# A change to a kernel

A Trainium2 kernel in Tile. Each change is traced through the code before it is run; then its result is given, and at the end why.

## The inputs

The reference program's inputs, by name, type and shape:

~~~text
L0_attn_x: float32 [16, 256, 256]
L0_attn_wq_codes: float32 [256, 2048]
L0_attn_wq_scales: float32 [8, 2048]
L0_attn_bq: float32 [2048]
L0_attn_wk_codes: float32 [256, 2048]
L0_attn_wk_scales: float32 [8, 2048]
L0_attn_bk: float32 [2048]
L0_attn_wv_codes: float32 [256, 2048]
L0_attn_wv_scales: float32 [8, 2048]
L0_attn_bv: float32 [2048]
L0_attn_wo_codes: float32 [2048, 256]
L0_attn_wo_scales: float32 [64, 256]
L0_attn_bo: float32 [256]
L0_ffn_gate_weight: float32 [64, 256]
L0_ffn_Wg: float32 [64, 176, 256]
L0_ffn_Wu: float32 [64, 176, 256]
L0_ffn_Wd: float32 [64, 256, 176]
L0_ffn_Sg: float32 [352, 256]
L0_ffn_Su: float32 [352, 256]
L0_ffn_Sd: float32 [256, 352]
~~~

## The kernel

This version passes the check below.

~~~python
import math
from contextlib import ExitStack
import concourse.bass as bass
import concourse.tile as tile
from concourse import mybir
from concourse._compat import with_exitstack
from concourse.masks import make_identity, make_upper_triangular
F32 = mybir.dt.float32
F32R = mybir.dt.float32r
I32 = mybir.dt.int32
U32 = mybir.dt.uint32
AF = mybir.ActivationFunctionType
ALU = mybir.AluOpType
AX = mybir.AxisListType
PSUM = bass.MemoryType.PSUM
P = 128
B, S, D = 16, 256, 256
NH, HD = 16, 128
FEAT = NH * HD
T = B * S
NC = T // P
DC = D // P
QB = 32
HPG = 4
NPC = NH // HPG
E, M, CAP, K = 64, 176, 96, 6
NG, TG, GS = 8, 3, 8
MH = M // 2
MS = 352
EPS = 1e-5
SC = 1.0 / math.sqrt(HD)
FLOOR = -87.3
EG = 4
CG = 4
MS_CH = [(0, 128), (128, 128), (256, 96)]
RW = D + 16
ME, MW = D + 1, D + 1 + K
EWB = 5
NY = 3
EY = 44
SG0 = NC // CG // 2
LOW = 0xFFF
BARRIER = (2, 2, 0, 1, 2, 3, 2, 1)
MANT = 0x7FFFFF
@with_exitstack
def block_kernel(ctx, tc, x, wq, sq, wk, sk, wv, sv, wo, so, bqk, bv, bo, gateT, wg, wu, wd, sgT, suT, sdT, out):
    nc = tc.nc
    x_v = x.rearrange("(c p) d -> p c d", p=P)
    out_v = out.rearrange("(c p) d -> p c d", p=P)
    dram = ctx.enter_context(tc.tile_pool(name="dram", bufs=1, space=bass.MemoryType.DRAM))
    h_d = dram.tile([T, D], F32, name="h_d")
    hT_d = dram.tile([P, NC // CG, DC, CG * P], F32, name="hT_d")
    ovT_d = dram.tile([E, T], F32, name="ovT_d")
    buf_d = dram.tile([E * CAP, RW], F32, name="buf_d")
    y_ds = [dram.tile([T, D], F32, name=f"y{i}_d") for i in range(NY)]
    keep = ctx.enter_context(tc.tile_pool(name="keep", bufs=1))
    xs = keep.tile([P, NC, D], F32, name="xs")
    lastt = keep.tile([P, E], F32, name="lastt")
    ident = keep.tile([P, P], F32, name="ident")
    eps_t = keep.tile([P, 1], F32, name="eps_t")
    nc.vector.memset(eps_t, EPS)
    make_identity(nc, ident)
    def layer_stats(pool, src, n, tag, out):
        st = pool.tile([P, n, 6], F32, tag=f"{tag}st", name=f"{tag}st")
        mv = pool.tile([P, n, 2], F32, tag=f"{tag}mv", name=f"{tag}mv")
        for c in range(n):
            nc.vector.bn_stats(st[:, c, :], src[:, c, :])
            nc.vector.bn_aggr(mv[:, c, :], st[:, c, :])
            if c == 1 and n > 2:
                yield
        sd = pool.tile([P, n], F32, tag=f"{tag}sd", name=f"{tag}sd")
        rs = pool.tile([P, n], F32, tag=f"{tag}rs", name=f"{tag}rs")
        nc.scalar.activation(sd, mv[:, :, 1], AF.Sqrt, bias=eps_t)
        nc.vector.reciprocal(rs, sd)
        out[:] = mv, rs
        yield
    def attention(split):
        wt = F32R if split else F32
        nm_ = "a" if split else "b"
        ph1, ph0 = ExitStack(), ExitStack()
        rc = ph0.enter_context(tc.tile_pool(name="rc" + nm_, bufs=1, side="right"))
        psm = ph0.enter_context(tc.tile_pool(name="psm" + nm_, bufs=2, side="right", space=PSUM, reuse_waits="tile"))
        rt = None
        wp = ph1.enter_context(tc.tile_pool(name="wp" + nm_, bufs=1))
        cp = ph1.enter_context(tc.tile_pool(name="cp" + nm_, bufs=1))
        at = ph1.enter_context(tc.tile_pool(name="at" + nm_, bufs=2))
        ps = ph1.enter_context(tc.tile_pool(name="ps" + nm_, bufs=2, space=PSUM))
        tri0 = rc.tile([P, P], F32, name="tri0")
        make_upper_triangular(nc, tri0, diag=False)
        tri = rc.tile([P, P], F32R, name="tri")
        nc.vector.tensor_copy(tri, tri0)
        ones = rc.tile([P, P], F32R, name="ones")
        nc.vector.tensor_scalar(ones, tri0, 0.0, 1.0, ALU.mult, ALU.add)
        iota = rc.tile([P, E], F32, name="iota")
        nc.gpsimd.iota(iota, [[1, E]], base=0, channel_multiplier=0, allow_small_or_imprecise_dtypes=True)
        base = rc.tile([P, E], F32, name="base")
        nc.gpsimd.iota(base, [[CAP, E]], base=1, channel_multiplier=0, allow_small_or_imprecise_dtypes=True)
        tokid = rc.tile([P, NC], F32, name="tokid")
        nc.gpsimd.iota(tokid, [[P, NC]], base=0, channel_multiplier=1, allow_small_or_imprecise_dtypes=True)
        toki = rc.tile([P, NC], I32, name="toki")
        nc.gpsimd.iota(toki, [[P, NC]], base=0, channel_multiplier=1)
        far = rc.tile([P, 1], F32, name="far")
        nc.gpsimd.iota(far, [[0, 1]], base=8192, channel_multiplier=8192, allow_small_or_imprecise_dtypes=True)
        nc.vector.memset(lastt, 0.0)
        run = rc.tile([P, E], F32, name="run")
        nc.vector.memset(run, 0.0)
        stage = ExitStack()
        wk2 = stage.enter_context(tc.tile_pool(name="wk2" + nm_, bufs=2, side="right"))
        NR = HPG * P // QB
        under = wk2.tile([NR, HPG * P], F32, tag="sb", name="under", bufs=2)
        nc.gpsimd.iota(under, [[1, HPG * P]], base=0, channel_multiplier=-QB, allow_small_or_imprecise_dtypes=True)
        sel = wk2.tile([NR, HPG, P], wt, name="sel", bufs=1)
        from0 = wk2.tile([NR, HPG * P], F32, tag="scale", name="from0", bufs=4)
        nc.vector.tensor_scalar(from0, under, 0.0, None, ALU.is_ge)
        nc.vector.scalar_tensor_tensor(
            sel.rearrange("r k p -> r (k p)"), under, float(QB), from0, ALU.is_lt, ALU.mult
        )
        zero = cp.tile([P, 256], F32, name="zero")
        empty = cp.tile([CAP, RW], F32, name="empty")
        nc.gpsimd.memset(empty[:, D:RW], 0.0)
        nc.gpsimd.iota(empty[:, D : D + 1].bitcast(I32), [[0, 1]], base=T, channel_multiplier=1)
        nc.gpsimd.memset(empty[:, ME : ME + K], -1.0)
        FW = HPG * HD
        views = {
            "wq": (wq.rearrange("(c p) f -> p c f", p=P), sq),
            "wk": (wk.rearrange("(c p) f -> p c f", p=P), sk),
            "wv": (wv.rearrange("(c p) f -> p c f", p=P), sv),
            "wo": (wo.rearrange("(h p) d -> p h d", p=P), so),
        }
        ws, fetched = {}, {}
        def piece_of(nm, j):
            codes, scales = views[nm]
            if nm == "wo":
                return codes[:, j * HPG : (j + 1) * HPG, :], scales[j * NR : (j + 1) * NR, :]
            return codes[:, :, j * FW : (j + 1) * FW], scales[:, j * FW : (j + 1) * FW]
        def fetch(nm, j):
            codes, scales = piece_of(nm, j)
            a, f = codes.shape[1] // 2, codes.shape[2]
            s = wk2.tile([NR, FW], F32, tag="scale", name=f"s{nm}{j}", bufs=4)[0 : scales.shape[0], 0:f]
            nc.sync.dma_start(s, scales)
            cs = []
            for i in range(2):
                c = wk2.tile([P, a, f], F32, tag="codes", name=f"c{nm}{j}_{i}", bufs=7)
                nc.sync.dma_start(c, codes[:, i * a : (i + 1) * a, :])
                cs.append(c.rearrange("p a f -> p (a f)"))
            fetched[nm, j] = cs, s
        def make_piece(nm, j, on_path):
            n, f = (HPG, D) if nm == "wo" else (DC, FW)
            ws[nm, j] = wp.tile([P, n, f], wt, tag=f"{nm}{j}", name=f"{nm}{j}")
            w = ws[nm, j].rearrange("p a f -> p (a f)")
            cs, s = fetched.pop((nm, j))
            r = s.shape[0]
            if split:
                sr = wk2.tile([NR, FW], F32R, tag="sr", name=f"sr{nm}{j}", bufs=1)[0:r, 0:f]
                nc.scalar.copy(sr, s)
                s = sr
            for i in range(2):
                half = slice(i * FW, (i + 1) * FW)
                pb = psm.tile([P, FW], F32, tag="misc", name=f"sp{nm}{j}_{i}")
                for k in range(n // 2):
                    nc.tensor.matmul(
                        pb[:, k * f : (k + 1) * f], lhsT=sel[0:r, i * (n // 2) + k, :], rhs=s, start=True, stop=True
                    )
                if on_path:
                    nc.vector.tensor_mul(w[:, half], cs[i], pb)
                else:
                    sb = wk2.tile([P, FW], F32, tag="sb", name=f"sb{nm}{j}_{i}", bufs=2)
                    nc.scalar.copy(sb, pb)
                    nc.gpsimd.tensor_mul(w[:, half], cs[i], sb)
        with tc.manual_schedule(engines={mybir.EngineType.SP}):
            nc.sync.dma_start(xs[:, 0:2, :], x_v[:, 0:2, :])
            first = ["wq", "wk", "wv"]
            for nm in first:
                fetch(nm, 0)
            bqk_t = cp.tile([P, NH, 2], F32, name="bqk_t")
            nc.scalar.dma_start(bqk_t, bqk)
            bv_t = cp.tile([P, NH], F32, name="bv_t")
            nc.scalar.dma_start(bv_t, bv)
            later = [(HPG * (j - 1) + i, nm, j) for j in range(1, NPC) for i, nm in enumerate(("wv", "wq", "wk"))]
            later += [(HPG * (NPC - 1) + j, "wo", j) for j in range(NPC)]
            for n, (_, nm, j) in enumerate(later):
                fetch(nm, j)
                if n == 2:
                    nc.sync.dma_start(xs[:, 2:8, :], x_v[:, 2:8, :])
            for c in range(8, NC, 8):
                nc.sync.dma_start(xs[:, c : c + 8, :], x_v[:, c : c + 8, :])
            bo_t = rc.tile([P, D], F32, name="bo_t")
            nc.sync.dma_start(bo_t, bo.partition_broadcast(P))
            gate_t = rc.tile([P, DC, E], F32, name="gate_t")
            last_in = nc.sync.dma_start(gate_t, gateT.rearrange("(c p) e -> p c e", p=P))
        if split:
            bits = cp.tile([P, FW], I32, name="bits")
            nc.vector.memset(bits, 0)
            sc_bits = cp.tile([P, 4, P], I32, name="sc_bits")
            with tc.issue_after(last_in.ins):
                for i, sv_ in enumerate((sq, sk, sv, so)):
                    nc.sync.dma_start(
                        sc_bits[:, i, :].bitcast(F32), sv_.rearrange("a b -> (a b)").rearrange("(p f) -> p f", p=P)
                    )
        def parts_of(pool, shape, tag, name, bufs):
            if not split:
                return [pool.tile(shape, F32, tag=tag, name=name, bufs=bufs)]
            return [pool.tile(shape, F32R, tag=f"{tag}{i}", name=f"{name}_{i}", bufs=bufs) for i in range(2)]
        def clear_slots():
            with tc.issue_after(marks[-1].ins):
                nc.vector.memset(empty[:, 0:D], 0.0)
            nc.sync.dma_start(buf_d.rearrange("(e c) d -> c e d", c=CAP), empty.unsqueeze(1).to_broadcast([CAP, E, RW]))
        def clear_sums(i):
            with tc.issue_after(marks[-1].ins):
                nc.vector.memset(zero, 0.0)
            r0 = 0 if i else SG0 * CG * P
            n = (T - r0) // P
            nc.sync.dma_start(
                y_ds[i][r0:T].rearrange("(p r) d -> p r d", p=P), zero.unsqueeze(1).to_broadcast([P, n, D])
            )
        in_mv = cp.tile([P, NC, 2], F32, name="in_mv")
        in_rs = cp.tile([P, NC], F32, name="in_rs")
        in_done = [0]
        def in_stats(c0, n, finish=True):
            for c in range(c0, c0 + n):
                st = at.tile([P, 6], F32, tag="inst", name=f"inst{c}")
                nc.vector.bn_stats(st, xs[:, c, :])
                nc.vector.bn_aggr(in_mv[:, c, :], st)
            if finish:
                done = slice(in_done[0], c0 + n)
                in_done[0] = c0 + n
                nc.scalar.activation(in_rs[:, done], in_mv[:, done, 1], AF.Sqrt, bias=eps_t)
                nc.vector.reciprocal(in_rs[:, done], in_rs[:, done])
        xnT = {}
        def norm_in(b):
            xn = at.tile([P, 2, D], F32, tag="xn", name=f"xn{b}")
            for c in range(2):
                n = 2 * b + c
                nc.vector.tensor_scalar(
                    xn[:, c, :], xs[:, n, :], in_mv[:, n, 0:1], in_rs[:, n : n + 1], ALU.subtract, ALU.mult
                )
            pt = psm.tile([P, DC, S], F32, tag="misc", name=f"xnp{b}")
            for dc in range(DC):
                for c in range(2):
                    nc.tensor.transpose(pt[:, dc, c * P : (c + 1) * P], xn[:, c, dc * P : (dc + 1) * P], ident)
            xnT[b] = parts_of(at, [P, DC, S], "xnT", f"xnT{b}", 2)
            nc.scalar.copy(xnT[b][0], pt)
            if split:
                nc.vector.tensor_tensor(xnT[b][1], pt, xnT[b][0].bitcast(F32), ALU.subtract)
        vs = {}
        def project_v(b, j, c):
            if c == 0:
                vs[b, j] = at.tile([P, 2, FW], F32, tag="v", name=f"v{b}_{j}", bufs=2)
            pv = psm.tile([P, FW], F32, tag="misc", name=f"pv{b}_{j}_{c}")
            terms = [(x, dc) for dc in range(DC) for x in xnT[b]]
            for i, (x, dc) in enumerate(terms):
                nc.tensor.matmul(
                    pv, lhsT=x[:, dc, c * P : (c + 1) * P], rhs=ws["wv", j][:, dc, :],
                    start=i == 0, stop=i == len(terms) - 1,
                )
            nc.scalar.copy(vs[b, j][:, c, :], pv)
        qks, pexp, pT, oT = {}, {}, {}, {}
        marks = []
        def project_qk(b, h):
            j, o = h // HPG, (h % HPG) * HD
            pq = ps.tile([P, 2, S], F32, tag="qk", name=f"pq{b}_{h}")
            for m, w in enumerate((ws["wq", j], ws["wk", j])):
                terms = [(x, dc) for dc in range(DC) for x in xnT[b]]
                for i, (x, dc) in enumerate(terms):
                    nc.tensor.matmul(
                        pq[:, m, :], lhsT=w[:, dc, o : o + HD], rhs=x[:, dc, :],
                        start=i == 0, stop=i == len(terms) - 1,
                    )
            qk = at.tile([P, 2, S], F32, tag="qk", name=f"qk{b}_{h}", bufs=3)
            marks[0:] = [nc.vector.tensor_tensor(qk, pq, bqk_t[:, h, :].unsqueeze(2).to_broadcast([P, 2, S]), ALU.add)]
            qks[b, h] = qk
        def scores(b, h):
            qk = qks.pop((b, h))
            sc = ps.tile([P, 2, S], F32, tag="sc", name=f"sc{b}_{h}")
            for c in range(2):
                nc.tensor.matmul(sc[:, c, :], lhsT=qk[:, 0, c * P : (c + 1) * P], rhs=qk[:, 1, :], start=True, stop=True)
            nm = at.tile([P, 2], F32, tag="nm", name=f"nm{b}_{h}")
            nc.vector.tensor_reduce(nm, sc, AX.X, ALU.max, negate=True)
            nms = at.tile([P, 2], F32, tag="nms", name=f"nms{b}_{h}")
            nc.vector.tensor_scalar_mul(nms, nm, SC)
            pe = at.tile([P, 2, S], F32, tag="pe", name=f"pe{b}_{h}", bufs=3)
            ssum = at.tile([P, 2], F32, tag="ssum", name=f"ssum{b}_{h}")
            for c in range(2):
                nc.scalar.activation(
                    pe[:, c, :], sc[:, c, :], AF.Exp, bias=nms[:, c : c + 1], scale=SC, accum_out=ssum[:, c : c + 1]
                )
            rs = at.tile([P, 2], F32, tag="rsum", name=f"rsum{b}_{h}")
            nc.vector.reciprocal(rs, ssum)
            for c in range(2):
                nc.vector.tensor_scalar_mul(pe[:, c, :], pe[:, c, :], rs[:, c : c + 1])
            pexp[b, h] = pe
        def turn(b, h):
            pe = pexp.pop((b, h))
            pt = ps.tile([P, 2, S], F32, tag="pt", name=f"pt{b}_{h}", bufs=1)
            for kc in range(2):
                for c in range(2):
                    nc.tensor.transpose(pt[:, kc, c * P : (c + 1) * P], pe[:, c, kc * P : (kc + 1) * P], ident)
            pT[b, h] = at.tile([P, 2, S], F32, tag="pT", name=f"pT{b}_{h}")
            nc.scalar.copy(pT[b, h], pt)
        def weigh(b, h):
            if h == 0:
                oT[b] = parts_of(at, [P, NH, S], "oT", f"oT{b}", 1)
            t = pT.pop((b, h))
            v, o = vs[b, h // HPG], (h % HPG) * HD
            po = ps.tile([P, S], F32, tag="o", name=f"po{b}_{h}", bufs=1)
            for kc in range(2):
                nc.tensor.matmul(po, lhsT=v[:, kc, o : o + HD], rhs=t[:, kc, :], start=kc == 0, stop=kc == 1)
            nc.vector.tensor_scalar_add(oT[b][0][:, h, :], po, bv_t[:, h : h + 1])
            if split:
                nc.vector.scalar_tensor_tensor(
                    oT[b][1][:, h, :], po, bv_t[:, h : h + 1], oT[b][0][:, h, :].bitcast(F32), ALU.add, ALU.subtract
                )
        att = {}
        def project_out(b):
            g = b // 2
            if b % 2 == 0:
                att[g] = rt.tile([P, CG, D], F32, tag="att", name=f"att{g}", bufs=1)
            o = oT.pop(b)
            for c in range(2):
                pp = psm.tile([P, D], F32, tag="misc", name=f"pp{b}_{c}")
                terms = [(x, h) for h in range(NH) for x in o]
                for i, (x, h) in enumerate(terms):
                    nc.tensor.matmul(
                        pp, lhsT=x[:, h, c * P : (c + 1) * P], rhs=ws["wo", h // HPG][:, h % HPG, :],
                        start=i == 0, stop=i == len(terms) - 1,
                    )
                nc.vector.tensor_tensor(att[g][:, (b % 2) * 2 + c, :], pp, bo_t, ALU.add)
        def last_tokens():
            pl = psm.tile([E, P], F32, tag="misc", name="lastp")
            nc.tensor.transpose(pl, lastt, ident)
            lf = rt.tile([E, 1], F32, name="lf")
            nc.vector.tensor_reduce(lf, pl, AX.X, ALU.max)
            li = rt.tile([E, 1], I32, name="li")
            nc.vector.tensor_copy(li, lf)
            hl = rt.tile([E, D], F32, name="hl")
            nc.gpsimd.indirect_dma_start(
                out=hl, out_offset=None, in_=h_d[:, :],
                in_offset=bass.IndirectOffsetOnAxis(ap=li[:, 0:1], axis=0),
                bounds_check=T - 1, oob_is_err=False,
            )
            hls.append(hl)
        hls = []
        def put_last():
            ins = nc.gpsimd.dma_start(buf_d.rearrange("(e c) d -> e c d", c=CAP)[:, CAP - 1, 0:D], hls[0])
            tc.declare_no_dep(ins.ins, group="scatter" + nm_, reason="the scatters fill no last slot")
            tc.add_to_no_dep_group("scatter" + nm_, ins.ins)
        def route(c0, n):
            g, c1 = c0 // CG, c0 % CG
            final = c0 + n == NC
            mid = c0 + n <= NC - CG
            fine = c0 + n <= NC - 2 * CG
            def halves():
                for c in range(0, n, 2):
                    yield range(c, c + 2)
            def tile_of(*shape, dt=F32, tag, bufs=1):
                t = rt.tile([P, CG * shape[0], *shape[1:]], dt, tag=tag, name=f"{tag}{c0}", bufs=bufs)
                return t[:, 0 : n * shape[0]]
            a = att[g][:, c1 : c1 + n, :]
            out = []
            for _ in layer_stats(rt, a, n, "n2", out):
                if mid:
                    yield
            mv, rs = out
            for cs in halves():
                for c in cs:
                    nc.vector.tensor_scalar(
                        a[:, c, :], a[:, c, :], mv[:, c, 0:1], rs[:, c : c + 1], ALU.subtract, ALU.mult
                    )
                if fine:
                    yield
            x1 = xs[:, c0 : c0 + n, :]
            nc.vector.tensor_add(x1, x1, a)
            yield
            h = tile_of(1, RW, tag="h", bufs=2)
            out = []
            for _ in layer_stats(rt, x1, n, "n3", out):
                if mid:
                    yield
            mv, rs = out
            for cs in halves():
                for c in cs:
                    nc.vector.tensor_scalar(
                        h[:, c, 0:D], x1[:, c, :], mv[:, c, 0:1], rs[:, c : c + 1], ALU.subtract, ALU.mult
                    )
                if fine and cs[0] == 0:
                    yield
            nc.gpsimd.dma_start(h_d.rearrange("(c p) d -> p c d", p=P)[:, c0 : c0 + n, :], h[:, :, 0:D])
            nc.vector.tensor_copy(h[:, :, D].bitcast(I32), toki[:, c0 : c0 + n])
            nc.vector.memset(h[:, :, MW + K : RW], 0.0)
            yield
            hT = rt.tile([P, DC, CG * P], F32, tag="hT", name=f"hT{c0}")[:, :, 0 : n * P]
            for dc in range(DC):
                pt = psm.tile([P, n * P], F32, tag="misc", name=f"hp{c0}_{dc}")
                for c in range(n):
                    nc.tensor.transpose(pt[:, c * P : (c + 1) * P], h[:, c, dc * P : (dc + 1) * P], ident)
                nc.scalar.copy(hT[:, dc, :], pt)
            nc.scalar.dma_start(hT_d[:, g, :, c1 * P : (c1 + n) * P], hT)
            yield
            pl = psm.tile([P, n, E], F32, tag="misc", name=f"pl{c0}")
            for c in range(n):
                for dc in range(DC):
                    nc.tensor.matmul(
                        pl[:, c, :], lhsT=hT[:, dc, c * P : (c + 1) * P], rhs=gate_t[:, dc, :],
                        start=dc == 0, stop=dc == DC - 1,
                    )
            mx = tile_of(1, tag="mx")
            nc.vector.tensor_reduce(mx, pl, AX.X, ALU.max)
            z = tile_of(1, E, tag="z")
            nc.vector.tensor_tensor(z, pl, mx.unsqueeze(2).to_broadcast([P, n, E]), ALU.subtract)
            ez = tile_of(1, E, tag="ez")
            nc.scalar.activation(ez, z, AF.Exp)
            yield
            gm = tile_of(1, NG, tag="gm")
            nc.vector.tensor_reduce(gm, z.rearrange("p c (g s) -> p c g s", s=GS), AX.X, ALU.max)
            gv = tile_of(1, 8, tag="gv")
            gi = tile_of(1, 8, dt=U32, tag="gi")
            for cs in halves():
                for c in cs:
                    nc.vector.max(gv[:, c, :], gm[:, c, :])
                    nc.vector.max_index(gi[:, c, :], gv[:, c, :], gm[:, c, :])
                if fine:
                    yield
            gf = tile_of(1, TG, tag="gf")
            nc.vector.tensor_copy(gf, gi[:, :, 0:TG])
            go = tile_of(1, TG, NG, tag="go")
            nc.vector.tensor_tensor(
                go, iota[:, 0:NG].unsqueeze(1).unsqueeze(1).to_broadcast([P, n, TG, NG]),
                gf.unsqueeze(3).to_broadcast([P, n, TG, NG]), ALU.is_equal,
            )
            gk = tile_of(1, NG, tag="gk")
            nc.vector.tensor_reduce(gk, go.rearrange("p c k g -> p c g k"), AX.X, ALU.add)
            gb = tile_of(1, NG, tag="gb")
            nc.vector.tensor_scalar(gb, gk, -FLOOR, FLOOR, ALU.mult, ALU.add)
            if fine:
                yield
            key = tile_of(1, E, tag="key")
            key4 = key.rearrange("p c (g s) -> p (c g) s", s=GS)
            nc.vector.scalar_tensor_tensor(
                key4, z.rearrange("p c (g s) -> p (c g) s", s=GS), FLOOR,
                gk.rearrange("p c g -> p (c g)").unsqueeze(2).to_broadcast([P, n * NG, GS]), ALU.max, ALU.mult,
            )
            nc.vector.tensor_tensor(
                key4, key4, gb.rearrange("p c g -> p (c g)").unsqueeze(2).to_broadcast([P, n * NG, GS]), ALU.add
            )
            yield
            kv = tile_of(1, 8, tag="kv")
            ki = tile_of(1, 8, dt=U32, tag="ki")
            for cs in halves():
                for c in cs:
                    nc.vector.max(kv[:, c, :], key[:, c, :])
                    nc.vector.max_index(ki[:, c, :], kv[:, c, :], key[:, c, :])
                if fine:
                    yield
            k2 = tile_of(2, tag="k2")
            nc.vector.tensor_copy(k2.rearrange("p (c k) -> p c k", k=2), ki[:, :, K:8])
            oh = tile_of(2, E, tag="oh")
            nc.vector.tensor_tensor(
                oh, iota.unsqueeze(1).to_broadcast([P, n * 2, E]), k2.unsqueeze(2).to_broadcast([P, n * 2, E]), ALU.is_equal
            )
            oh4 = oh.rearrange("p (c k) e -> p c k e", k=2)
            if fine:
                yield
            for c in range(n):
                nc.vector.match_replace(key[:, c, :], kv[:, c, :], key[:, c, :], 1.0)
            if fine:
                yield
            mk = tile_of(1, E, dt=F32R, tag="mk")
            mkf = mk.bitcast(F32)
            nc.vector.scalar_tensor_tensor(mk, key, 0.5, oh4[:, :, 0, :], ALU.is_ge, ALU.subtract)
            nc.vector.tensor_tensor(mk, mkf, oh4[:, :, 1, :], ALU.subtract)
            if not final:
                yield
            runs = rt.tile([P, CG + 1, E], F32R, tag="runs", name=f"runs{c0}")
            nc.vector.tensor_copy(runs[:, 0, :], run)
            for c in range(n):
                nc.vector.tensor_add(runs[:, c + 1, :], runs[:, c, :].bitcast(F32), mkf[:, c, :])
                nc.vector.scalar_tensor_tensor(
                    lastt, mkf[:, c, :], tokid[:, c0 + c : c0 + c + 1], lastt, ALU.mult, ALU.max
                )
                if fine and c == 1:
                    yield
            nc.vector.tensor_copy(run, runs[:, n, :].bitcast(F32))
            pp = psm.tile([P, n, E], F32, tag="misc", name=f"pos{c0}")
            nc.tensor.matmul(pp, lhsT=ones, rhs=runs[:, 0:n, :], start=True, stop=False)
            nc.tensor.matmul(pp, lhsT=tri, rhs=mk, start=False, stop=True)
            pos = tile_of(1, E, tag="key")
            nc.scalar.copy(pos, pp)
            if final:
                last_tokens()
            ek = tile_of(1, 8, tag="ek")
            nc.scalar.activation(ek, kv, AF.Exp)
            zs = tile_of(1, tag="zs")
            nc.vector.tensor_reduce(zs, ez, AX.X, ALU.add)
            zr = tile_of(1, tag="zr")
            nc.vector.reciprocal(zr, zs)
            nc.vector.tensor_tensor(
                h[:, :, MW : MW + K], ek[:, :, 0:K], zr.unsqueeze(2).to_broadcast([P, n, K]), ALU.mult
            )
            nc.vector.tensor_copy(h[:, :, ME : ME + K], ki[:, :, 0:K])
            yield
            low = tile_of(1, E, tag="low")
            nc.vector.scalar_tensor_tensor(low, pos, float(CAP - 1), mkf, ALU.is_lt, ALU.mult)
            num = tile_of(1, E, tag="z")
            nc.vector.tensor_tensor(num, pos, base.unsqueeze(1).to_broadcast([P, n, E]), ALU.add)
            nc.vector.tensor_tensor(num, num, low, ALU.mult)
            if fine:
                yield
            sv = tile_of(1, 8, tag="sv")
            for c in range(n):
                nc.vector.max(sv[:, c, :], num[:, c, :])
            ov = tile_of(1, 8, tag="ov")
            nc.vector.tensor_scalar(ov, sv, 0.0, far, ALU.is_equal, ALU.mult)
            si = tile_of(1, 8, dt=I32, tag="si", bufs=2)
            nc.vector.scalar_tensor_tensor(si, ov, -1.0, sv, ALU.add, ALU.add)
            for c in range(n):
                for k in range(K):
                    ins = nc.gpsimd.indirect_dma_start(
                        out=buf_d[:, :],
                        out_offset=bass.IndirectOffsetOnAxis(ap=si[:, c, k : k + 1], axis=0),
                        in_=h[:, c, :], in_offset=None,
                        bounds_check=E * CAP - 1, oob_is_err=False,
                    )
                    tc.declare_no_dep(ins.ins, group="scatter" + nm_, reason="no two write one row within the bound")
                    tc.add_to_no_dep_group("scatter" + nm_, ins.ins)
            if final:
                put_last()
            yield
            wov = tile_of(1, E, tag="z")
            nc.vector.tensor_tensor(wov, mkf, low, ALU.subtract)
            nc.vector.tensor_tensor(ez, ez, zr.unsqueeze(2).to_broadcast([P, n, E]), ALU.mult)
            nc.vector.tensor_tensor(wov, wov, ez, ALU.mult)
            pt = psm.tile([E, n * P], F32, tag="misc", name=f"wovp{c0}")
            for c in range(n):
                nc.tensor.transpose(pt[:, c * P : (c + 1) * P], wov[:, c, :], ident)
            yield
            ovT = rt.tile([P, DC, CG * P], F32, tag="hT", name=f"ovT{c0}")[0:E, 0, 0 : n * P]
            nc.scalar.copy(ovT, pt)
            nc.scalar.dma_start(ovT_d[:, c0 * P : (c0 + n) * P], ovT)
        def check_codes(n):
            todo = [(nm, j, i) for nm in views for j in range(NPC) for i in range(2)]
            if chks:
                with tc.issue_after(marks[-1].ins):
                    nc.vector.tensor_tensor(bits, bits, chks.pop(), ALU.bitwise_or)
            if n < len(todo):
                nm, j, i = todo[n]
                codes = piece_of(nm, j)[0]
                a = codes.shape[1] // 2
                t = rt.tile([P, a, codes.shape[2]], F32, tag="chk", name=f"chk{nm}{j}_{i}")
                nc.sync.dma_start(t, codes[:, i * a : (i + 1) * a, :])
                chks.append(t.rearrange("p a f -> p (a f)").bitcast(I32))
        chks = []
        def find_bits():
            nc.vector.tensor_scalar(bits, bits, LOW, None, ALU.bitwise_and)
            nc.vector.tensor_scalar(sc_bits, sc_bits, MANT, None, ALU.bitwise_and)
            f2 = cp.tile([P, 2], F32, name="f2")
            nc.vector.tensor_reduce(f2[:, 0:1], bits, AX.X, ALU.max)
            nc.vector.tensor_reduce(f2[:, 1:2], sc_bits.rearrange("p a b -> p (a b)"), AX.X, ALU.max)
            f1 = cp.tile([P, 1], F32, name="f1")
            nc.vector.tensor_reduce(f1, f2, AX.X, ALU.max)
            pf = psm.tile([1, P], F32, tag="misc", name="pf")
            nc.tensor.transpose(pf, f1, ident)
            ff = cp.tile([1, 1], F32, name="ff")
            nc.vector.tensor_reduce(ff, pf, AX.X, ALU.max)
            flag = keep.tile([1, 1], I32, name="flag")
            nc.vector.tensor_scalar_min(flag, ff, 1.0)
            return flag
        flag = None
        in_stats(0, 2)
        norm_in(0)
        for nm in first:
            make_piece(nm, 0, True)
        for c in range(2):
            project_v(0, 0, c)
        steps = [(b, h) for b in range(B) for h in range(NH)]
        n = len(steps)
        routing = []
        for i in range(n + 4):
            if i < n:
                b, h = steps[i]
                if later and later[0][0] == i:
                    make_piece(*later.pop(0)[1:], False)
                    if not later:
                        stage.close()
                        rt = ph0.enter_context(
                            tc.tile_pool(name="rt" + nm_, bufs=1, side="right", reuse_waits="tile")
                        )
                if 2 <= i < 8 or 18 <= i < 10 + NC:
                    with tc.issue_after(marks[0].ins):
                        in_stats(i if i < 8 else i - 10, 1, i in (7, 9 + NC))
                if i == 20:
                    clear_slots()
                if i in (28, 40, 60):
                    clear_sums((28, 40, 60).index(i))
                if h == 10 and b + 1 < B:
                    norm_in(b + 1)
                project_qk(b, h)
            if 1 <= i <= n:
                scores(*steps[i - 1])
            if i < n and i % 2 == 0 and i + HPG < n:
                bb, hh = steps[i + HPG]
                project_v(bb, hh // HPG, (i % HPG) // 2)
            if 2 <= i <= n + 1:
                turn(*steps[i - 2])
            if i >= 4 and i % NH == 3:
                bb = i // NH - 1
                project_out(bb)
                if bb == B - 2:
                    routing.append(route(2 * bb, 2))
                elif bb % 2 == 1 and bb < B - 1:
                    routing.append(route(2 * bb - 2, CG))
            if 3 <= i <= n + 2:
                weigh(*steps[i - 3])
            if routing and next(routing[0], 0) == 0:
                routing.pop(0)
            if split and i >= 88 and i % 4 == 0:
                check_codes((i - 88) // 4)
            if split and i == 232:
                with tc.issue_after(marks[0].ins):
                    flag = find_bits()
        for r in routing:
            for _ in r:
                pass
        ph1.close()
        return flag, route(NC - 2, 2), ph0
    def ffn(nm_, last_route, ph0):
        EN = mybir.EngineType
        ph2, ph3, ph4 = ExitStack(), ExitStack(), ExitStack()
        cp = ph2.enter_context(tc.tile_pool(name="cp2" + nm_, bufs=1, reuse_waits="tile"))
        ep = ph2.enter_context(tc.tile_pool(name="ep" + nm_, bufs=2, reuse_waits="tile"))
        ewp = ph3.enter_context(tc.tile_pool(name="ewp" + nm_, bufs=EWB, reuse_waits="tile"))
        ps = ph2.enter_context(tc.tile_pool(name="ps2" + nm_, bufs=2, space=PSUM, reuse_waits="tile"))
        eids = cp.tile([CAP, E], F32, name="eids")
        nc.gpsimd.iota(eids, [[1, E]], base=0, channel_multiplier=0, allow_small_or_imprecise_dtypes=True)
        last = cp.tile([CAP, 1], F32, name="last")
        nc.gpsimd.iota(last, [[0, 1]], base=0, channel_multiplier=1, allow_small_or_imprecise_dtypes=True)
        nc.vector.tensor_scalar(last, last, float(CAP - 1), None, ALU.is_equal)
        ol = cp.tile([E, D], F32, name="ol")
        sg_t = cp.tile([P, DC, MS], F32, name="sg_t")
        nc.sync.dma_start(sg_t, sgT.rearrange("(c p) m -> p c m", p=P))
        su_t = cp.tile([P, DC, MS], F32, name="su_t")
        nc.sync.dma_start(su_t, suT.rearrange("(c p) m -> p c m", p=P))
        sd_t = cp.tile([P, len(MS_CH), D], F32, name="sd_t")
        for i, (m0, m) in enumerate(MS_CH):
            nc.sync.dma_start(sd_t[0:m, i, :], sdT[m0 : m0 + m, :])
        hTs, aTs, gus = {}, {}, {}
        def load_h(g):
            hTs[g] = ep.tile([P, DC, CG * P], F32, tag="hT", name=f"hs{g}")
            nc.scalar.dma_start(hTs[g], hT_d[:, g])
        def shared_in(g, i, ws=(0, 1)):
            m0, m = MS_CH[i]
            for w in ws:
                w = (sg_t, su_t)[w]
                pg = ps.tile([P, CG * P], F32, tag="a", name=f"sp{g}_{i}", bufs=4)
                for dc in range(DC):
                    nc.tensor.matmul(
                        pg[0:m, :], lhsT=w[:, dc, m0 : m0 + m], rhs=hTs[g][:, dc, :], start=dc == 0, stop=dc == DC - 1
                    )
                gus.setdefault((g, i), []).append(pg)
        def shared_act(g, i):
            m = MS_CH[i][1]
            if i == 0:
                aTs[g] = ep.tile([P, len(MS_CH), CG * P], F32, tag="aT", name=f"aT{g}")
            pg, pu = gus.pop((g, i))
            sg = ep.tile([P, CG * P], F32, tag="ssg", name=f"ssg{g}_{i}")
            nc.scalar.activation(sg[0:m, :], pg[0:m, :], AF.Silu)
            nc.vector.tensor_mul(aTs[g][0:m, i, :], sg[0:m, :], pu[0:m, :])
        def shared_out(po, g, c, start, stop):
            for i, (m0, m) in enumerate(MS_CH):
                nc.tensor.matmul(
                    po, lhsT=aTs[g][0:m, i, c * P : (c + 1) * P], rhs=sd_t[0:m, i, :],
                    start=start and i == 0, stop=stop and i == len(MS_CH) - 1,
                )
        ss = {}
        def shared_put(g, c):
            if c == 0:
                ss[g] = ep.tile([P, CG, D], F32, tag="ssg2", name=f"s{g}", bufs=1)
            s = ss[g]
            po = ps.tile([P, 2, D], F32, tag="o", name=f"so{g}_{c}")
            for i in range(2):
                shared_out(po[:, i, :], g, c + i, True, True)
            nc.scalar.copy(s[:, c : c + 2, :], po)
            if c and g < SG0:
                nc.scalar.dma_start(y_ds[0][g * CG * P : (g + 1) * CG * P].rearrange("(c p) d -> p c d", p=P), s)
        NG_ = E // EG
        wts, bns, bTs, wcs, toks, prods, acts, obs = {}, {}, {}, {}, {}, {}, {}, {}
        def group_tile(name):
            return ewp.tile([P, EG * (2 * DC * M + 2 * D)], F32, tag="w", name=name)
        def load_group(g, js=None):
            if g not in wts:
                t = group_tile(f"w{g}")
                n = EG * DC * M
                wts[g] = [t[:, i * n : (i + 1) * n].rearrange("p (e c m) -> p e c m", e=EG, c=DC) for i in range(2)]
                wts[g].append(t[0:MH, 2 * n :].rearrange("p (e c d) -> p e c d", e=EG, c=2))
            j0, j1 = (0, EG) if js is None else (js, js + 1)
            for a, b in zip(wts[g], (wg, wu, wd)):
                nc.sync.dma_start(a[:, j0:j1], b[:, g * EG + j0 : g * EG + j1])
        def shared_steps():
            late = []
            for g in range(SG0):
                for i in range(len(MS_CH)):
                    shared_in(g, i, (0,))
                    yield
                    shared_in(g, i, (1,))
                    for f in late:
                        f()
                    late = [lambda g=g, i=i: shared_act(g, i)]
                    if i == 0 and 1 <= g < SG0 - 1:
                        load_h(g + 1)
                    yield
                    if i == 1 and g >= 1:
                        for c in range(0, CG, 2):
                            shared_put(g - 1, c)
                            yield
            shared_act(SG0 - 1, len(MS_CH) - 1)
            yield
            for c in range(0, CG, 2):
                shared_put(SG0 - 1, c)
        with tc.manual_schedule(engines={EN.PE, EN.DVE, EN.Activation, EN.SP}):
            load_h(0)
            load_h(1)
            for g in range(EWB):
                load_group(g)
            sh = shared_steps()
            for fill in BARRIER:
                for _ in range(fill):
                    next(sh)
                next(last_route, None)
            for _ in last_route:
                next(sh, None)
            for _ in sh:
                pass
        ph0.close()
        xp = ph4.enter_context(tc.tile_pool(name="xp" + nm_, bufs=2, side="right", reuse_waits="tile"))
        pst = ph4.enter_context(tc.tile_pool(name="pst" + nm_, bufs=2, side="right", space=PSUM, reuse_waits="tile"))
        def load_buf(g, j=None):
            if g not in bns:
                bns[g] = xp.tile([CAP, EG, RW], F32, tag="bn", name=f"bn{g}", bufs=5)
            rows = buf_d.rearrange("(g j c) d -> g c j d", j=EG, c=CAP)[g]
            if j is None:
                nc.gpsimd.dma_start(bns[g], rows)
            else:
                nc.sync.dma_start(bns[g][:, j], rows[:, j])
        def slot_weights(g):
            bn = bns[g]
            eq = xp.tile([CAP, EG, K], F32, tag="eq", name=f"eq{g}")
            nc.vector.tensor_tensor(
                eq, bn[:, :, ME : ME + K],
                eids[:, g * EG : (g + 1) * EG].unsqueeze(2).to_broadcast([CAP, EG, K]), ALU.is_equal,
            )
            nc.vector.tensor_tensor(eq, eq, bn[:, :, MW : MW + K], ALU.mult)
            wcs[g] = xp.tile([CAP, EG], F32, tag="wc", name=f"wc{g}")
            nc.vector.tensor_reduce(wcs[g], eq, AX.X, ALU.add)
            nc.vector.tensor_scalar_add(wcs[g], wcs[g], last[:, 0:1])
            toks[g] = xp.tile([CAP, EG], I32, tag="tok", name=f"tok{g}", bufs=5)
            nc.vector.tensor_copy(toks[g], bn[:, :, D].bitcast(I32))
        def rows_turn(e):
            bn, j = bns[e // EG], e % EG
            pt = pst.tile([P, DC, CAP], F32, tag="t", name=f"bp{e}")
            for dc in range(DC):
                nc.tensor.transpose(pt[:, dc, :], bn[:, j, dc * P : (dc + 1) * P], ident[0:CAP, 0:CAP])
            bTs[e] = xp.tile([P, DC, CAP], F32, tag="bT", name=f"bT{e}", bufs=3)
            nc.vector.tensor_copy(bTs[e], pt)
        def expert_in(e):
            g, j = e // EG, e % EG
            bT = bTs.pop(e)
            pg = ps.tile([CAP, 2, M], F32, tag="a", name=f"pg{e}", bufs=4)
            for m in range(2):
                for dc in range(DC):
                    nc.tensor.matmul(
                        pg[:, m, :], lhsT=bT[:, dc, :], rhs=wts[g][m][:, j, dc, :], start=dc == 0, stop=dc == DC - 1
                    )
            sg = xp.tile([CAP, M], F32, tag="sg", name=f"sg{e}")
            nc.scalar.activation(sg, pg[:, 0, :], AF.Silu)
            return sg, pg
        def expert_mul(e, sg, pg):
            prods[e] = xp.tile([CAP, M], F32, tag="prod", name=f"prod{e}")
            nc.vector.tensor_mul(prods[e], sg, pg[:, 1, :])
        def expert_turn(e):
            a = prods.pop(e)
            pt = pst.tile([MH, 2, CAP], F32, tag="t", name=f"ap{e}")
            for mc in range(2):
                nc.tensor.transpose(pt[:, mc, :], a[:, mc * MH : (mc + 1) * MH], ident[0:CAP, 0:CAP])
            acts[e] = xp.tile([MH, 2, CAP], F32, tag="act", name=f"act{e}")
            nc.vector.tensor_copy(acts[e], pt)
        def expert_out(e):
            g, j = e // EG, e % EG
            if j == 0:
                obs[g] = xp.tile([CAP, EG, D], F32, tag="ob", name=f"ob{g}", bufs=3)
            a = acts.pop(e)
            po = ps.tile([CAP, D], F32, tag="o", name=f"eo{e}")
            for mc in range(2):
                nc.tensor.matmul(po, lhsT=a[:, mc, :], rhs=wts[g][2][:, j, mc, :], start=mc == 0, stop=mc == 1)
            nc.scalar.mul(obs[g][:, j, :], po, wcs[g][:, j : j + 1])
            nc.gpsimd.indirect_dma_start(
                out=y_ds[e % (NY if e < EY else 2)][:, :],
                out_offset=bass.IndirectOffsetOnAxis(ap=toks[g][:, j : j + 1], axis=0),
                in_=obs[g][:, j, :], in_offset=None,
                bounds_check=T - 1, oob_is_err=False, compute_op=ALU.add,
            )
            if j == EG - 1:
                nc.scalar.dma_start(ol[g * EG : (g + 1) * EG, :], obs[g][CAP - 1 : CAP, :, :])
        G = SG0 + 1
        ends = [0, G, 1, 2, G + 1, 3, SG0, G + 2]
        pieces = {0: (G + 1, 1), 1: (G + 1, 2), 2: (G + 2, 0), 4: (G + 2, 1), 5: (G + 2, 2)}
        ys, ovTs, stat = {}, {}, {}
        Y, V = CG * D, CG * P
        def place(t, at, g, i):
            ys.setdefault(g, {})[i] = t[:, at : at + Y].rearrange("p (c d) -> p c d", d=D)
        def load_sum(g, i):
            nc.sync.dma_start(ys[g][i], y_ds[i][g * V : (g + 1) * V].rearrange("(c p) d -> p c d", p=P))
        def load_ov(t, at, g):
            ovTs[g] = t[0:E, at : at + V]
            nc.sync.dma_start(ovTs[g], ovT_d[:, g * V : (g + 1) * V])
        def load_early(k):
            if k < EWB:
                t = group_tile(f"y{k}")
                if k < 2:
                    for n in range(4):
                        place(t, n * Y, ends[4 * k + n], 2)
                        load_sum(ends[4 * k + n], 2)
                else:
                    for n in range(4):
                        place(t, n * Y, ends[2 * (k - 2) + n // 2], n % 2)
                load_ov(t, 4 * Y, ends[k])
                return
            for n in range(5):
                t = xp.tile([P, EG * RW], F32, tag="bn", name=f"yr{n}", bufs=5)
                if n == 0:
                    load_ov(t, 0, ends[5])
                    load_ov(t, V, ends[6])
                else:
                    place(t, 0, ends[6 + (n - 1) // 2], (n - 1) % 2)
            t = xp.tile([P, Y], F32, tag="ob", name="yo", bufs=3)
            load_ov(t, 0, ends[7])
        with tc.manual_schedule():
            for g in range(EWB):
                load_buf(g)
            rows_turn(0)
            rows_turn(1)
            slot_weights(0)
            load_h(SG0)
            load_h(G)
            for e in range(E + 2):
                g, j = e // EG, e % EG
                if e + 2 < E:
                    rows_turn(e + 2)
                if e < E:
                    sg, pg = expert_in(e)
                if e in (24, 32, 40):
                    shared_in(SG0, (e - 24) // 8)
                if 1 <= e <= E:
                    expert_turn(e - 1)
                if e < E:
                    expert_mul(e, sg, pg)
                if e in (25, 33, 41):
                    shared_act(SG0, (e - 25) // 8)
                    if e == 41:
                        load_h(G + 1)
                if e in (46, 54):
                    shared_put(SG0, (e - 46) // 4)
                if j == 2 and g + 1 < NG_:
                    slot_weights(g + 1)
                if e >= 2:
                    expert_out(e - 2)
                if e >= E:
                    shared_in(G, 0, (e - E,))
                g, j = divmod(e - 1, EG)
                if g >= 1:
                    if g + EWB - 1 < NG_:
                        load_buf(g + EWB - 1, j)
                        load_group(g + EWB - 1, j)
                    elif j == 0:
                        load_early(g + EWB - 1 - NG_)
            ph5 = ExitStack()
            yp = ph5.enter_context(tc.tile_pool(name="yp" + nm_, bufs=2, reuse_waits="tile"))
            def put_out(g, c):
                y = ys[g][2][:, c : c + 2, :]
                po = ps.tile([P, 2, D], F32, tag="o", name=f"ov{g}_{c}")
                for i in range(2):
                    if g > SG0:
                        shared_out(po[:, i, :], g, c + i, True, False)
                    nc.tensor.matmul(
                        po[:, i, :], lhsT=ovTs[g][:, (c + i) * P : (c + i + 1) * P], rhs=ol, start=g <= SG0, stop=True
                    )
                return lambda: nc.vector.tensor_tensor(y, y, po, ALU.add)
            def sum_two(g):
                nc.gpsimd.tensor_add(ys[g][0], ys[g][0], ys[g][1])
            def take_stats(g, c, n):
                y = ys[g][0][:, c : c + n, :]
                nc.vector.tensor_add(y, y, ys[g][2][:, c : c + n, :])
                st = yp.tile([P, n, 6], F32, tag=f"st{n}", name=f"st{g}_{c}")
                mv = yp.tile([P, n, 2], F32, tag=f"mv{n}", name=f"mv{g}_{c}")
                for i in range(n):
                    nc.vector.bn_stats(st[:, i, :], y[:, i, :])
                    nc.vector.bn_aggr(mv[:, i, :], st[:, i, :])
                rs = yp.tile([P, n], F32, tag=f"rs{n}", name=f"rs{g}_{c}")
                nc.scalar.activation(rs, mv[:, :, 1], AF.Sqrt, bias=eps_t)
                stat[g, c] = rs, mv
            def norm_out(g, c, n, eng):
                y = ys[g][0][:, c : c + n, :]
                rs, mv = stat.pop((g, c))
                nc.vector.reciprocal(rs, rs)
                nb = yp.tile([P, n], F32, tag=f"nb{n}", name=f"nb{g}_{c}")
                nc.vector.scalar_tensor_tensor(nb, mv[:, :, 0], -1.0, rs, ALU.mult, ALU.mult)
                for i in range(n):
                    nc.scalar.activation(y[:, i, :], y[:, i, :], AF.Identity, bias=nb[:, i : i + 1], scale=rs[:, i : i + 1])
                return lambda: (
                    eng.tensor_add(y, y, xs[:, g * CG + c : g * CG + c + n, :]),
                    nc.sync.dma_start(out_v[:, g * CG + c : g * CG + c + n, :], y),
                )
            load_early(EWB)
            nc.gpsimd.tensor_add(ys[SG0][2], ys[SG0][2], ss[SG0])
            for g in ends:
                for i in range(2):
                    load_sum(g, i)
            shared_in(G, 1)
            shared_act(G, 0)
            shared_in(G, 2)
            shared_act(G, 1)
            load_h(G + 2)
            shared_in(G + 1, 0)
            shared_act(G, 2)
            sum_two(ends[0])
            act = lambda: shared_act(G + 1, 0)
            for n, g in enumerate(ends):
                if n + 1 < len(ends):
                    add = [put_out(g, 0), put_out(g, 2)]
                    if act:
                        act()
                        act = None
                    if n in pieces:
                        shared_in(*pieces[n])
                        act = lambda u=pieces[n]: shared_act(*u)
                    for f in add:
                        f()
                    take_stats(g, 0, CG)
                    f = norm_out(g, 0, CG, nc.gpsimd)
                    sum_two(ends[n + 1])
                    f()
                    continue
                for c in (0, 2):
                    put_out(g, c)()
                    take_stats(g, c, 2)
                    norm_out(g, c, 2, nc.gpsimd if c == 0 else nc.vector)()
            ph5.close()
            ph4.close()
            ph3.close()
            ph2.close()
    flag, r, ph0 = attention(True)
    ffn("a", r, ph0)
    more = nc.values_load(flag[0:1, 0:1], min_val=0, max_val=1)
    with tc.If(more != 0):
        _, r, ph0 = attention(False)
        ffn("b", r, ph0)
def kernel(**inputs):
    import numpy as np
    import concourse.bacc as bacc
    from concourse.bass_utils import run_bass_kernel_spmd
    a = {k: np.asarray(v) for k, v in inputs.items()}
    A, F = "L0_attn_", "L0_ffn_"
    def experts_in(w):
        return w.reshape(E, M, DC, P).transpose(3, 0, 2, 1)
    arrays = {
        "x": a[A + "x"].reshape(T, D),
        "wq": a[A + "wq_codes"], "sq": a[A + "wq_scales"],
        "wk": a[A + "wk_codes"], "sk": a[A + "wk_scales"],
        "wv": a[A + "wv_codes"], "sv": a[A + "wv_scales"],
        "wo": a[A + "wo_codes"], "so": a[A + "wo_scales"],
        "bqk": np.stack([a[A + "bq"].reshape(NH, HD).T, a[A + "bk"].reshape(NH, HD).T], axis=2),
        "bv": a[A + "bv"].reshape(NH, HD).T,
        "bo": a[A + "bo"],
        "gateT": a[F + "gate_weight"].T,
        "wg": experts_in(a[F + "Wg"]),
        "wu": experts_in(a[F + "Wu"]),
        "wd": a[F + "Wd"].reshape(E, D, 2, MH).transpose(3, 0, 2, 1),
        "sgT": a[F + "Sg"].T, "suT": a[F + "Su"].T, "sdT": a[F + "Sd"].T,
    }
    arrays = {k: np.ascontiguousarray(v) for k, v in arrays.items()}
    nc = bacc.Bacc("TRN2", target_bir_lowering=False, num_devices=1)
    args = [
        nc.dram_tensor(k, v.shape, mybir.dt.from_np(v.dtype), kind="ExternalInput").ap() for k, v in arrays.items()
    ]
    args.append(nc.dram_tensor("out", (T, D), F32, kind="ExternalOutput").ap())
    with tile.TileContext(nc) as tc:
        block_kernel(tc, *args)
    r = run_bass_kernel_spmd(nc, [arrays], core_ids=[0])
    return r.results[0]["out"].reshape(B, S, D)
~~~

## The check

Each version is built for the chip and then run in the instruction-level simulator with its race detector on. The run must end, and the outputs must be finite and agree with the reference within bounds. A version can fail by a data race, a semaphore race, a deadlock, NaN or inf, wrong values, a read of memory that it has not written, or a refusal by the build. The simulator fills memory that was never written with NaN and refuses most reads of bytes that still belong to an earlier tile. Tile gives a tile its slot at its first write; tiles of one tag take their slots in the order in which the code first writes them, while other ready work may be reordered; a deadlock over slots is found when the kernel is built.

## Change 1, to the kernel above

~~~diff
--- before.py
+++ after.py
@@ -893,9 +893,11 @@
                 for i in range(n):
                     nc.vector.bn_stats(st[:, i, :], y[:, i, :])
                     nc.vector.bn_aggr(mv[:, i, :], st[:, i, :])
+                stat[g, c] = mv
+            def take_root(g, c, n):
                 rs = yp.tile([P, n], F32, tag=f"rs{n}", name=f"rs{g}_{c}")
-                nc.scalar.activation(rs, mv[:, :, 1], AF.Sqrt, bias=eps_t)
-                stat[g, c] = rs, mv
+                nc.scalar.activation(rs, stat[g, c][:, :, 1], AF.Sqrt, bias=eps_t)
+                stat[g, c] = rs, stat[g, c]
             def norm_out(g, c, n, eng):
                 y = ys[g][0][:, c : c + n, :]
                 rs, mv = stat.pop((g, c))
@@ -904,10 +906,8 @@
                 nc.vector.scalar_tensor_tensor(nb, mv[:, :, 0], -1.0, rs, ALU.mult, ALU.mult)
                 for i in range(n):
                     nc.scalar.activation(y[:, i, :], y[:, i, :], AF.Identity, bias=nb[:, i : i + 1], scale=rs[:, i : i + 1])
-                return lambda: (
-                    eng.tensor_add(y, y, xs[:, g * CG + c : g * CG + c + n, :]),
-                    nc.sync.dma_start(out_v[:, g * CG + c : g * CG + c + n, :], y),
-                )
+                eng.tensor_add(y, y, xs[:, g * CG + c : g * CG + c + n, :])
+                nc.sync.dma_start(out_v[:, g * CG + c : g * CG + c + n, :], y)
             load_early(EWB)
             nc.gpsimd.tensor_add(ys[SG0][2], ys[SG0][2], ss[SG0])
             for g in ends:
@@ -921,27 +921,31 @@
             shared_in(G + 1, 0)
             shared_act(G, 2)
             sum_two(ends[0])
-            act = lambda: shared_act(G + 1, 0)
+            act, norm = (G + 1, 0), None
             for n, g in enumerate(ends):
-                if n + 1 < len(ends):
-                    add = [put_out(g, 0), put_out(g, 2)]
-                    if act:
-                        act()
-                        act = None
-                    if n in pieces:
-                        shared_in(*pieces[n])
-                        act = lambda u=pieces[n]: shared_act(*u)
-                    for f in add:
-                        f()
-                    take_stats(g, 0, CG)
-                    f = norm_out(g, 0, CG, nc.gpsimd)
+                tail = n + 1 == len(ends)
+                add = [put_out(g, 0), put_out(g, 2)]
+                if n in pieces:
+                    shared_in(*pieces[n])
+                if not tail:
                     sum_two(ends[n + 1])
+                if norm:
+                    norm_out(norm, 0, CG, nc.gpsimd)
+                if tail:
+                    break
+                for f in add:
                     f()
-                    continue
-                for c in (0, 2):
-                    put_out(g, c)()
-                    take_stats(g, c, 2)
-                    norm_out(g, c, 2, nc.gpsimd if c == 0 else nc.vector)()
+                take_stats(g, 0, CG)
+                if act:
+                    shared_act(*act)
+                act, norm = pieces.get(n), g
+                take_root(g, 0, CG)
+            for f, c in zip(add, (0, 2)):
+                f()
+                take_stats(g, c, 2)
+                take_root(g, c, 2)
+            norm_out(g, 0, 2, nc.gpsimd)
+            norm_out(g, 2, 2, nc.vector)
             ph5.close()
             ph4.close()
             ph3.close()
~~~

### Trace

1. Hunks in order.
 - Hunk 1 splits `take_stats`. It now ends with `stat[g, c] = mv`, and a new `take_root(g, c, n)` creates the `rs{n}` tile, issues the Sqrt and stores `rs, stat[g, c]`. Tags are `st/mv/rs` in pool `yp`, bufs 2.
 - Hunk 2 makes `norm_out` issue its final add and output DMA itself instead of returning a lambda.
 - Hunk 3 rewrites the final loop. The norm of group n moves into trip n+1; `shared_act` moves after the following `shared_in` and after `take_stats`; the tail puts both halves first and normalises both at the end. It touches PSUM tags "a" (4) and "o" (2), `ep` tags `aT`, `ssg`, `hT`, and the `yp` tags.

2. Names and shapes of hunk 1. Constants: NC=32, SG0=4, G=5, `ends = [0,5,1,2,6,3,4,7]`, `pieces = {0:(6,1), 1:(6,2), 2:(7,0), 4:(7,1), 5:(7,2)}`. `stat[g, c][:, :, 1]` is the mv tile [P,n,2] sliced to [P,n], as before. The right side of `stat[g, c] = rs, stat[g, c]` is evaluated first, so the entry becomes `(rs, mv)`, and `rs, mv = stat.pop((g, c))` unpacks it in that order. Could `norm_out` ever pop a bare mv? In the loop `take_root(g, 0, CG)` runs in the same trip as `take_stats`, and the pop comes a trip later. In the tail `take_root(g, c, 2)` precedes both `norm_out` calls. Every pop finds a pair.

3. Group coverage. Trip 0: norm None, so nothing is normalised; `norm` becomes 0. Trip 1 normalises group 0, trip 4 normalises group 2, trip 7 normalises `ends[6]`=4 and then breaks. After the loop `g` is still 7 and `add` holds its two closures, which `zip(add, (0, 2))` pairs with the right halves. Its norms are on keys (7,0) and (7,2), n=2. All eight groups are stored once to `out_v[:, g*CG+c : ...]`.

4. Does `take_stats` see a finished sum of tables 0 and 1? `sum_two(ends[0])` stands before the loop, and trip n issues `sum_two(ends[n + 1])` while not tail. Group 5's sum is issued in trip 0 and read in trip 1; group 7's in trip 6 and read after the loop. `f()` (adding po into `ys[g][2]`) precedes `take_stats`, which reads `ys[g][2]`, in both places. The arithmetic per element is unchanged.

5. Shared-expert activations. Is aT complete before each `put_out` with g > 4?
 - Group 5, trip 1: acts (5,0), (5,1), (5,2) precede the loop.
 - Group 6, trip 4: `act` starts as (6,0) and is run in trip 0; `pieces.get(0)`=(6,1) runs in trip 1; (6,2) runs in trip 2. All earlier than trip 4.
 - Group 7, trip 7: (7,0) is set at the end of trip 2 and runs in trip 3; trip 3 sets `pieces.get(3)`=None, so trip 4 runs none; (7,1) runs in trip 5; (7,2) runs in trip 6.
 No act is dropped or repeated, and each `gus.pop` follows its `shared_in`.

6. Slots of PSUM tag "a", bufs 4. The swap places `shared_in` ahead of the pending act, so is there a cycle? Before the loop: (5,1), act (5,0), (5,2), act (5,1), (6,0), act (5,2). On entry only (6,0)'s two tiles are unread. Trip 0 adds (6,1): four live, taking (5,2)'s slots, whose readers were issued before. Act (6,0) then frees two. Trip 1: (6,2) takes (6,0)'s slots, with (6,1) pending: four. Trip 2: (7,0) takes (6,1)'s, whose act ran in trip 1; (6,2) is pending: four. Trip 3 consumes (7,0), leaving none. Trip 4: (7,1), two live. Trip 5: (7,2), four live, then act (7,1). Trip 6 consumes the last. The count reaches exactly 4 and never 5, and each new tile's slot is freed by instructions earlier in the code.

7. Tag "o", bufs 2. Each trip first writes two tiles. From trip 1 on, their previous tenants are read by the closures of the previous trip, run by `for f in add: f()`. In trip 7 the previous tenants were read in trip 6. The tail formerly alternated put and add; now both puts precede both adds, which needs two slots, and two exist. Access to the same bank and quadrant by two engines at the same time is a hardware error per the Trainium skill's PSUM page. Here PE writes a tile and DVE reads it only after, a dependency Tile tracks, while the other tile is in another bank.

8. `aT` (2 slots): 4, 5, 6, 7 in turn. aT[7] is first written in trip 3 by act (7,0) and takes aT[5]'s slot. Its readers are the PE matmuls of trip 1. That is earlier, so no wait looks ahead. `hT`: group 7 loads before the loop, into group 5's slot, after `shared_in(G, 2)`; unaffected. `ssg` is consumed inside each `shared_act`.

9. `yp` tiles with the longer life. mv4 and rs4 of group n now live until `norm_out` in trip n+1, which precedes that trip's `take_stats`. One live, two slots. The tail has two each of st2, mv2, rs2 and nb2, both mv2/rs2 alive until the norms: exactly two slots. The tags and sizes all existed before, so space does not grow.

10. In-order waits under `manual_schedule`. Trip 1 by engine:
 - PE: `put_out(5,0)`, `put_out(5,2)`, `shared_in(6,2)`, waiting on DVE work of trip 0.
 - DVE: reciprocal and nb for group 0, adds for 5, stats for 5, the multiply of act (6,1).
 - ACT: Identity for group 0, Silu for (6,1), Sqrt for 5.
 - GpSimd: `sum_two(1)`, then the final add for group 0.
 The reciprocal waits on the Sqrt of trip 0, which is behind Silu (6,0), which waits on matmuls before the loop. DVE's multiply waits on Silu (6,1), behind Identity, which waits on nb, earlier on DVE. All edges point backwards in code order, so no cycle can form. The tail has DVE add, stats, add, stats, while ACT issues two Sqrts, then DVE issues the reciprocals: also backwards.

11. Does any later access disturb y between its delayed norm and the store? `ys[g][0]` of distinct groups are distinct regions from `place`. `sum_two(ends[n+1])` writes another group's region. The deferred add reads `xs`, last written in routing. Tail halves are disjoint column ranges of one tile. On SP the output DMAs come after all `load_sum` calls, so a waiting store holds back no needed load. Operands are unchanged: GpSimd only adds SBUF tiles, and the PSUM read stays on `nc.vector`.

12. Weighing: no data edge is lost, the math is identical, and no slot request outruns its release. The riskiest change is the `shared_in` ahead of the pending act, which fills tag "a" exactly; `bufs=4` together with `shared_act(*act)` in the same trip closes it. The version is expected to pass.

Verdict before the run: it passes the check (chance of passing: 94 in 100).

### Result

The version produced NaN or inf.

~~~text
output 0 (16, 256, 256): relative error nan (under 2e-2 is asked for); farthest at (0, 0, 0): nan for -2.5050711631774902; 131072 of 1048576 elements are not finite
~~~

## Trying a fix

The message counts 131072 non-finite elements of 1048576, one eighth, with one at (0, 0, 0). One group of `ends` covers CG * P * D = 4 * 128 * 256 = 131072 elements, and group 0 covers the first 512 tokens. The change carries the pending group in `norm` and tests it with `if norm:`. Trip 0 sets `norm` to `g`, and `ends[0]` is 0, which is false in Python. Trip 1 therefore skips `norm_out(0, 0, CG, nc.gpsimd)`, then overwrites `norm` with 5. Group 0 is never normalised or stored, so its rows of `out` keep the NaN fill. Step 3 took that call as made. A repair has to tell group 0 from no group; testing against None does so at the fault. `if act:` tests None or a non-empty tuple and is sound.

~~~diff
--- before.py
+++ after.py
@@ -930,5 +930,5 @@
                 if not tail:
                     sum_two(ends[n + 1])
-                if norm:
+                if norm is not None:
                     norm_out(norm, 0, CG, nc.gpsimd)
                 if tail:
~~~

With the None test, trip 0 still skips the norm and trip 1 stores group 0, so all eight groups reach `out`. The new risk is group 0's own norm, which has not run: its `rs4` and `mv4` tiles live into trip 1, where two slots suffice, and its reciprocal, Identity and GpSimd add wait only on earlier instructions. Groups 5 to 4 already follow the same pattern, so a hidden second fault seems unlikely. Chance of passing: 96 in 100.

The patched version passed the check.

The run confirms that the None test cures the fault: all outputs are now finite and within the bounds, so group 0 is normalised and stored, and no second fault shows in the check. The patch adds no order beyond the norm that the change meant to issue and gives up no part of the change. No other printed guard has the slip. The patched version was not run on a chip.

## Why change 1 failed

In Python the number 0 and None both fail a truth test, so a variable that may hold index 0 or None needs a test against None. Before the change each trip normalised its own `g` at once, and no group number was put through a bare truth test. `norm_out` holds the only store to `out_v`. A chip would be harmed too (not run there): the same program would leave 512 rows of `out` with whatever they held before.

The trace in hindsight. Step 3 went wrong. It says "Trip 0: norm None, so nothing is normalised; `norm` becomes 0. Trip 1 normalises group 0". It wrote down the value 0 but never put it through `if norm:`. Evaluating the condition in trip 1, with the value that the same step had just set down, would have shown the skip, and with it seven groups stored where step 3 counts eight.

The error spread. Step 10 lists a reciprocal and nb, "Identity for group 0" and a final add for group 0 in trip 1, and none of them is issued in the failing version. Step 9 says that mv4 and rs4 live until `norm_out` in the next trip, which is false for group 0. Step 2 claims that a pop comes a trip later, but the entry `stat[0, 0]` is never popped. Step 1 says that the norm of each group moves into the next trip, and step 12 says that the math is identical and that the riskiest change is the `shared_in` ahead of the pending act; group 0 makes all three false.

The passing kernel called `norm_out(g, 0, CG, nc.gpsimd)` in every trip but the last, with no condition on a group number, and its `if act:` tested a lambda or None. That difference deserved a look when the change put a number behind the same kind of test.

To carry over. When a change defers work to the next loop trip through a variable that starts as None, evaluate its guard with every value it can hold, here group 0, and count the stores to the output.
